# A change to a kernel

A Trainium2 kernel in Tile for eight cores. Each change is traced through the code before it is run; then its result is given, and at the end why.

## The inputs

From the reference program:

~~~python
kernel_name = 'mk_adaln_d1_jaxref_r8_c57417'
~~~

The reference program's inputs, by name, type and shape, before any split over the cores:

~~~text
L0_attn_x: bfloat16 [4, 512, 256]
L0_attn_wq_codes: bfloat16 [256, 2048]
L0_attn_wq_scales: bfloat16 [8, 2048]
L0_attn_bq: bfloat16 [2048]
L0_attn_wk_codes: bfloat16 [256, 2048]
L0_attn_wk_scales: bfloat16 [8, 2048]
L0_attn_bk: bfloat16 [2048]
L0_attn_wv_codes: bfloat16 [256, 2048]
L0_attn_wv_scales: bfloat16 [8, 2048]
L0_attn_bv: bfloat16 [2048]
L0_attn_wo_codes: bfloat16 [2048, 256]
L0_attn_wo_scales: bfloat16 [64, 256]
L0_attn_bo: bfloat16 [256]
L0_ffn_W: bfloat16 [256, 256]
L0_ffn_gate_w: bfloat16 [8, 256]
L0_ffn_A: bfloat16 [8, 16, 256]
L0_ffn_B: bfloat16 [8, 256, 16]
L0_c: bfloat16 [4, 256]
L0_wmod: bfloat16 [256, 1536]
~~~

## The kernel

This version passes the check below.

~~~python
import concourse.bass as bass
import concourse.tile as tile
from concourse import mybir
from concourse.libnrt import (
    PhysicalAddress,
    get_dma_mask_from_physical,
    logical_to_physical_core_id,
)
F32 = mybir.dt.float32
F16 = mybir.dt.float16
BF = mybir.dt.bfloat16
ALU = mybir.AluOpType
ACTF = mybir.ActivationFunctionType
AX = mybir.AxisListType.X
POOL = mybir.EngineType.Pool
SCALE = 1.0 / float(128.0**0.5)
HPB = ("core_a", "core_b")
def input_shard_spec():
    cols = (None, "hbm")
    return {
        "L0_attn_x": (HPB, None, None),
        "L0_attn_wq_codes": cols,
        "L0_attn_wk_codes": cols,
        "L0_attn_wv_codes": cols,
        "L0_attn_wq_scales": cols,
        "L0_attn_wk_scales": cols,
        "L0_attn_wv_scales": cols,
        "L0_attn_bq": ("hbm",),
        "L0_attn_bk": ("hbm",),
        "L0_attn_bv": ("hbm",),
        "L0_attn_wo_codes": ("hbm", None),
        "L0_attn_wo_scales": ("hbm", None),
        "L0_c": (HPB, None),
    }
def _peer(arm, rank):
    logical = arm.logical - arm.logical % 8 + rank
    phys = logical_to_physical_core_id(logical, arm.node_id_4, trn_type="TRN2")
    mask = get_dma_mask_from_physical(int(arm) % 128, phys)
    return PhysicalAddress.from_phys(phys, node_id=arm.node_id_4), mask
def kernel(tc: tile.TileContext, ins: dict, outs: list) -> None:
    nc = tc.nc
    out = outs[0]
    g = {k.replace("L0_attn_", "").replace("L0_", ""): v for k, v in ins.items()}
    with (
        tc.tile_pool(name="const", bufs=1) as cp,
        tc.tile_pool(name="work", bufs=2) as wp,
        tc.tile_pool(name="ps_s", bufs=3, space=bass.MemoryType.PSUM) as ps_s,
        tc.tile_pool(name="ps_t", bufs=2, space=bass.MemoryType.PSUM) as ps_t,
        tc.tile_pool(name="ps_o", bufs=1, space=bass.MemoryType.PSUM) as ps_o,
        tc.tile_pool(name="ps_ot", bufs=1, space=bass.MemoryType.PSUM) as ps_ot,
        tc.tile_pool(name="ps_y", bufs=1, space=bass.MemoryType.PSUM) as ps_y,
    ):
        ENG = mybir.EngineType
        x_sb = cp.tile([128, 4, 256], BF, name="x_sb")
        c2 = cp.tile([2, 128], BF, name="c2")
        wma = cp.tile([128, 2, 512], BF, name="wma")
        wmb = cp.tile([128, 2, 1024], BF, name="wmb")
        wmv = g["wmod"].rearrange("(j p) n -> p j n", p=128)
        codes = {}
        scb = {}
        w16 = {}
        for n in ("k", "q", "v"):
            codes[n] = cp.tile([128, 2, 1024], BF, name=f"codes_{n}")
            scb[n] = cp.tile([128, 1024], BF, name=f"scb_{n}")
            w16[n] = cp.tile([128, 2, 1024], F16, name=f"w16_{n}")
        def load_codes(eng, n):
            eng.dma_start(
                out=codes[n][:], in_=g[f"w{n}_codes"].rearrange("(p j) n -> p j n", j=2)
            )
        def load_scales(eng, n):
            eng.dma_start(
                out=scb[n][:],
                in_=g[f"w{n}_scales"][:, :].unsqueeze(1).broadcast_to([8, 16, 1024]),
            )
        def dequant(n, f):
            cs = slice(f * 512, f * 512 + 512)
            nc.vector.tensor_tensor(
                w16[n][:, :, cs], codes[n][:, :, cs],
                scb[n][:, cs].unsqueeze(1).broadcast_to([128, 2, 512]), op=ALU.mult,
            )
        def mod_cols(wm, first, name, step):
            pm = ps_y.tile([128, 256], F32, name="pm", tag="y")
            for m in range(4):
                lo = first + (m // 2) * 256
                if step == 2:
                    sl = slice(lo + m % 2, lo + 256, 2)
                else:
                    sl = slice(lo + (m % 2) * 128, lo + (m % 2) * 128 + 128)
                for j in range(2):
                    nc.tensor.matmul(
                        pm[:, m : m + 1], lhsT=wm[:, j, sl], rhs=silu[:, j : j + 1],
                        start=(j == 0), stop=(j == 1),
                    )
            t = cp.tile([128, 4], F32, name=name)
            nc.vector.tensor_copy(t[:, 0:2], pm[:, 0:2])
            nc.vector.tensor_scalar(t[:, 2:4], pm[:, 2:4], 1.0, None, op0=ALU.add)
            return t
        def stats(src, name):
            n = src.shape[1]
            st = wp.tile([128, n, 6], F32, name=f"st_{name}")
            mv = wp.tile([128, n, 2], F32, name=f"mv_{name}")
            for t in range(n):
                nc.vector.bn_stats(st[:, t], src[:, t])
            for t in range(n):
                nc.vector.bn_aggr(mv[:, t], st[:, t])
            rs = wp.tile([128, n], F32, name=f"rs_{name}")
            nc.scalar.activation(rs[:], mv[:, :, 1], ACTF.Ln, bias=eps[:], scale=1.0)
            nc.scalar.activation(rs[:], rs[:], ACTF.Exp, scale=-0.5)
            return mv, rs
        ones16 = cp.tile([128, 128], F16, name="ones16")
        eps = cp.tile([128, 1], F32, name="eps")
        ident = cp.tile([128, 128], F16, name="ident")
        identb = cp.tile([128, 128], BF, name="identb")
        c16 = cp.tile([2, 128], F16, name="c16")
        cc_ = cp.tile([128, 2], F32, name="cc_")
        en = cp.tile([128, 2], F32, name="en")
        silu = cp.tile([128, 2], F16, name="silu")
        xn = cp.tile([128, 4, 256], F16, name="xn")
        hT = cp.tile([128, 2, 512], F16, name="hT")
        V = cp.tile([128, 4, 8, 129], F16, name="V")
        codes_o = cp.tile([128, 8, 256], BF, name="codes_o")
        sco = cp.tile([128, 8, 256], BF, name="sco")
        x_own = cp.tile([128, 2, 256], BF, name="x_own")
        bo_sb = cp.tile([1, 256], BF, name="bo_sb")
        rows = cp.tile([24, 128], BF, name="rows")
        fw = cp.tile([128, 2, 256], BF, name="fw")
        fa = cp.tile([128, 256], BF, name="fa")
        fg = cp.tile([8, 256], BF, name="fg")
        fb = cp.tile([128, 2, 8, 16], BF, name="fb")
        cols = cp.tile([128, 24], F32, name="cols")
        bqs = cp.tile([128, 8], F32, name="bqs")
        bvc = cp.tile([128, 8], F16, name="bvc")
        silub = cp.tile([128, 2, 128], F16, name="silub")
        with tc.manual_schedule():
            xv = g["x"][0].rearrange("(t p) d -> p t d", p=128)
            nc.sync.dma_start(out=x_sb[:, 0:2], in_=xv[:, 0:2])
            nc.scalar.dma_start(out=c2[:], in_=g["c"][0, :].rearrange("(j p) -> j p", p=128))
            nc.sync.dma_start(out=x_sb[:, 2:4], in_=xv[:, 2:4])
            nc.scalar.dma_start(out=wma[:], in_=wmv[:, :, 0:512])
            load_codes(nc.sync, "k")
            load_scales(nc.sync, "k")
            nc.scalar.preload_act_table_set("natural_log_exp_and_others")
            par_a = nc.scalar.snap(nc.scalar.partition_id() % 2)
            load_codes(nc.sync, "q")
            load_scales(nc.sync, "q")
            load_codes(nc.sync, "v")
            load_scales(nc.sync, "v")
            nc.sync.dma_start(out=wmb[:], in_=wmv[:, :, 512:1536])
            nc.sync.dma_start(out=codes_o[:], in_=g["wo_codes"].rearrange("(h d) n -> d h n", d=128))
            scv = g["wo_scales"].rearrange("(h b) n -> b h n", b=4)
            for b in range(4):
                nc.sync.dma_start(
                    out=sco[b * 32 : b * 32 + 32], in_=scv[b].unsqueeze(0).broadcast_to([32, 8, 256])
                )
            nc.sync.dma_start(out=fw[:], in_=g["ffn_W"].rearrange("(j p) n -> p j n", p=128))
            nc.sync.dma_start(out=fa[:], in_=g["ffn_A"].rearrange("e r h -> (e r) h"))
            for j in range(2):
                nc.sync.dma_start(
                    out=fb[:, j],
                    in_=g["ffn_B"][:, j * 128 : (j + 1) * 128, :].rearrange("e p r -> p e r"),
                )
            nc.vector.memset(ones16[:], 1.0)
            nc.vector.memset(eps[:], 1e-5)
            nc.gpsimd.affine_select(
                out=ident[:], in_=ones16[:], compare_op=ALU.is_equal, fill=0.0, base=0,
                pattern=[[-1, 128]], channel_multiplier=1,
            )
            for i, b in enumerate(("bq", "bk", "bv")):
                nc.gpsimd.dma_start(
                    out=rows[8 * i : 8 * i + 8, :], in_=g[b].rearrange("(h d) -> h d", d=128)
                )
            par_v = nc.vector.snap(nc.vector.partition_id() % 2)
            par_g = nc.gpsimd.snap(nc.gpsimd.partition_id() % 2)
            nc.gpsimd.dma_start(
                out=x_own[:],
                in_=g["x"][0, bass.ds(par_g * 256, 256), :].rearrange("(t p) d -> p t d", p=128),
            )
            nc.gpsimd.dma_start(out=bo_sb[:], in_=g["bo"][None, :])
            nc.gpsimd.dma_start(out=fg[:], in_=g["ffn_gate_w"][:, :])
            nc.gpsimd.memset(V[:, :, :, 128:129], 1.0)
            mv, rs = stats(x_sb, "ln1")
            nc.vector.tensor_copy(c16[:], c2[:])
            pc = ps_ot.tile([128, 1024], F16, name="pc", tag="ot")
            nc.tensor.transpose(pc[:, 0:2], c16[:], ident[0:2, 0:2])
            nc.vector.tensor_copy(cc_[:], pc[:, 0:2])
            nc.vector.tensor_scalar(en[:], cc_[:], -1.0, 80.0, op0=ALU.mult, op1=ALU.min)
            nc.scalar.activation(en[:], en[:], ACTF.Exp)
            ph = ps_t.tile([128, 2, 512], F16, name="ph", tag="pt")
            for t in range(4):
                nc.vector.tensor_scalar(
                    xn[:, t], x_sb[:, t], mv[:, t, 0:1], rs[:, t : t + 1],
                    op0=ALU.subtract, op1=ALU.mult,
                )
                if t == 0:
                    nc.vector.tensor_scalar(en[:], en[:], 1.0, None, op0=ALU.add)
                if t == 1:
                    nc.vector.reciprocal(en[:], en[:])
                if t == 2:
                    nc.vector.tensor_tensor(silu[:], en[:], cc_[:], op=ALU.mult)
            for t in range(4):
                if t == 3:
                    moda = mod_cols(wma, 0, "moda", 2)
                for j in range(2):
                    nc.tensor.transpose(
                        ph[:, j, t * 128 : (t + 1) * 128], xn[:, t, j::2], ident[:]
                    )
            for hf in range(2):
                dst = slice(hf * 256, hf * 256 + 256)
                off_v, off_a = ((p * 256 if hf else (1 - p) * 256) for p in (par_v, par_a))
                nc.vector.tensor_scalar(
                    hT[:, 0, dst], ph[:, 0, bass.ds(off_v, 256)],
                    moda[:, 2:3], moda[:, 0:1], op0=ALU.mult, op1=ALU.add,
                )
                nc.scalar.activation(
                    hT[:, 1, dst], ph[:, 1, bass.ds(off_a, 256)], ACTF.Identity,
                    bias=moda[:, 1:2], scale=moda[:, 3:4],
                )
            dequant("k", 0)
            nc.vector.tensor_copy(identb[:], ident[:])
            pr = ps_ot.tile([128, 1024], BF, name="pr", tag="ot")
            nc.tensor.transpose(pr[:, 0:24], rows[:], identb[0:24, 0:24])
            nc.vector.tensor_copy(cols[:], pr[:, 0:24])
            nc.vector.tensor_scalar(bqs[:], cols[:, 0:8], SCALE, None, op0=ALU.mult)
            nc.vector.tensor_copy(bvc[:], cols[:, 16:24])
            dequant("q", 0)
            for j in range(2):
                nc.gpsimd.tensor_scalar(silub[:, j], ones16[:], silu[:, j : j + 1], None, op0=ALU.mult)
        gate = cp.tile([128, 512], F32, name="gate")
        ga16 = cp.tile([128, 256], F16, name="ga16")
        wo16 = cp.tile([128, 8, 256], F16, name="wo16")
        brow = cp.tile([1, 256], F16, name="brow")
        st8 = {}
        def gates():
            pg = ps_s.tile([128, 512], F32, name="pg", tag="s")
            for i, first in enumerate((0, 768)):
                for j in range(2):
                    nc.tensor.matmul(
                        pg[:, i * 256 : (i + 1) * 256], lhsT=silub[:, j],
                        rhs=wmb[:, j, first : first + 256], start=(j == 0), stop=(j == 1),
                    )
            gmag = wp.tile([128, 512], F32, name="gmag")
            nc.scalar.activation(gmag[:], pg[:], ACTF.Abs, scale=2.0)
            gsgn = wp.tile([128, 512], F32, name="gsgn")
            nc.vector.tensor_scalar(gsgn[:], pg[:], 0.0, 0.5, op0=ALU.is_ge, op1=ALU.subtract)
            nc.vector.scalar_tensor_tensor(
                gate[:], gmag[:], 0.5, gsgn[:], op0=ALU.max, op1=ALU.mult
            )
            nc.gpsimd.tensor_copy(ga16[:], gate[:, 0:256])
            st8["modb"] = mod_cols(wmb, 256, "modb", 1)
            wos = cp.tile([128, 8, 256], F16, name="wos")
            for q in range(4):
                sl = slice(2 * q, 2 * q + 2)
                nc.gpsimd.tensor_tensor(wos[:, sl], codes_o[:, sl], sco[:, sl], op=ALU.mult)
                nc.gpsimd.tensor_tensor(
                    wo16[:, sl], wos[:, sl], ga16[:].unsqueeze(1).broadcast_to([128, 2, 256]),
                    op=ALU.mult,
                )
        def bias_row():
            pb = ps_s.tile([128, 512], F32, name="pb", tag="s")
            for h in range(8):
                nc.tensor.matmul(
                    pb[0:1, 0:256], lhsT=bvc[:, h : h + 1], rhs=wo16[:, h], start=(h == 0), stop=(h == 7)
                )
            gbo = cp.tile([1, 256], F32, name="gbo")
            nc.vector.scalar_tensor_tensor(
                gbo[:], bo_sb[:], 0.5, gate[0:1, 0:256], op0=ALU.mult, op1=ALU.mult
            )
            nc.vector.tensor_tensor(brow[:], pb[0:1, 0:256], gbo[:], op=ALU.add)
        KT = cp.tile([128, 8, 512], F16, name="KT")
        QT = cp.tile([128, 8, 512], F16, name="QT")
        def proj(n, h):
            if True:
                p = ps_s.tile([128, 512], F32, name="pkq", tag="s")
                for j in range(2):
                    nc.tensor.matmul(
                        p[:], lhsT=w16[n][:, j, h * 128 : (h + 1) * 128], rhs=hT[:, j],
                        start=(j == 0), stop=(j == 1),
                    )
                if n == "k":
                    nc.scalar.activation(
                        KT[:, h], p[:], ACTF.Identity, bias=cols[:, 8 + h : 9 + h], scale=1.0
                    )
                else:
                    nc.scalar.activation(
                        QT[:, h], p[:], ACTF.Identity, bias=bqs[:, h : h + 1], scale=SCALE
                    )
        def proj_v(f, t):
            p = ps_t.tile([128, 512], F32, name="pv", tag="pt")
            for j in range(2):
                nc.tensor.matmul(
                    p[:], lhsT=hT[:, j, t * 128 : (t + 1) * 128],
                    rhs=w16["v"][:, j, f * 512 : (f + 1) * 512], start=(j == 0), stop=(j == 1),
                )
            nc.vector.tensor_copy(
                V[:, t, f * 4 : f * 4 + 4, 0:128], p[:].rearrange("p (h d) -> p h d", d=128)
            )
        U = {}
        def st_a(u):
            qt, hp = u
            d = U[u] = {}
            d["pexp"] = wp.tile([128, 2, 512], F16, name="pexp", bufs=3)
            nm = wp.tile([128, 2], F32, name="nm", bufs=4)
            d["s"] = []
            for i in range(2):
                h = hp * 2 + i
                s = ps_s.tile([128, 512], F32, name="s", tag="s")
                nc.tensor.matmul(
                    s[:], lhsT=QT[:, h, qt * 128 : (qt + 1) * 128], rhs=KT[:, h], start=True, stop=True
                )
                nc.vector.tensor_reduce(nm[:, i : i + 1], s[:], AX, ALU.max, negate=True)
                nc.scalar.activation(
                    d["pexp"][:, i], s[:], ACTF.Exp, bias=nm[:, i : i + 1], scale=1.0
                )
        def st_b(u):
            d = U[u]
            pt = ps_t.tile([128, 2, 512], F16, name="pt", tag="pt")
            for i in range(2):
                for j in range(4):
                    nc.tensor.transpose(
                        pt[:, i, j * 128 : (j + 1) * 128], d["pexp"][:, i, j * 128 : (j + 1) * 128], ident[:]
                    )
            d["ptsb"] = wp.tile([128, 2, 512], F16, name="ptsb", bufs=3)
            nc.vector.tensor_copy(d["ptsb"][:], pt[:])
        def st_c(u):
            qt, hp = u
            d = U[u]
            o = d["o"] = ps_o.tile([128, 2, 129], F32, name="o", tag="o")
            for i in range(2):
                h = hp * 2 + i
                for j in range(4):
                    nc.tensor.matmul(
                        o[:, i], lhsT=d["ptsb"][:, i, j * 128 : (j + 1) * 128], rhs=V[:, j, h],
                        start=(j == 0), stop=(j == 3),
                    )
            rc = d["rc"] = wp.tile([128, 2, 1], F32, name="rc", bufs=4)
            nc.vector.reciprocal(rc[:], o[:, :, 128:129])
            d["on"] = wp.tile([128, 2, 128], F16, name="on", bufs=3)
            if qt == 0:
                nc.vector.tensor_tensor(
                    d["on"][:], o[:, :, 0:128], rc[:].broadcast_to([128, 2, 128]), op=ALU.mult
                )
        def st_n(u):
            d = U[u]
            if u[0] > 0:
                for i in range(2):
                    nc.scalar.activation(
                        d["on"][:, i], d["o"][:, i, 0:128], ACTF.Copy, scale=d["rc"][:, i]
                    )
        def st_t(u):
            d = U[u]
            ot = d["ot"] = ps_ot.tile([128, 2, 128], F16, name="ot", tag="ot")
            for i in range(2):
                nc.tensor.transpose(ot[:, i], d["on"][:, i], ident[:])
        def st_e(u):
            d = U[u]
            d["osb"] = wp.tile([128, 2, 128], F16, name="osb", bufs=3)
            nc.scalar.activation(d["osb"][:], d["ot"][:], ACTF.Copy)
        Y = {}
        def st_y(u):
            qt, hp = u
            d = U.pop(u)
            if hp == 0:
                Y[qt] = ps_y.tile([128, 256], F32, name="y", tag="y")
            for i in range(2):
                nc.tensor.matmul(
                    Y[qt][:], lhsT=d["osb"][:, i], rhs=wo16[:, hp * 2 + i],
                    start=(hp == 0 and i == 0), stop=False,
                )
            if hp == 3:
                nc.tensor.matmul(Y[qt][:], lhsT=ones16[0:1, :], rhs=brow[:], start=False, stop=True)
        ysend = cp.tile([128, 2, 256], F32, name="ysend")
        recv = cp.tile([128, 2, 256], F32, name="recv")
        def ffn_weights():
            wall = cp.tile([128, 2, 392], F16, name="wall")
            bt = cp.tile([128, 256], F16, name="bt")
            for j in range(2):
                pf = ps_ot.tile([128, 1024], BF, name="pf", tag="ot")
                cs = slice(j * 128, (j + 1) * 128)
                for o_ in range(2):
                    nc.tensor.transpose(pf[:, o_ * 128 : (o_ + 1) * 128], fw[:, o_, cs], identb[:])
                nc.tensor.transpose(pf[:, 256:264], fg[:, cs], identb[0:8, 0:8])
                nc.tensor.transpose(pf[:, 264:392], fa[:, cs], identb[:])
                nc.tensor.transpose(
                    pf[:, 512:640], fb[:, j].rearrange("p e r -> p (e r)"), identb[:]
                )
                nc.vector.tensor_tensor(wall[:, j, 0:256], pf[:, 0:256], gate[:, 256:512], op=ALU.mult)
                nc.scalar.activation(wall[:, j, 256:392], pf[:, 256:392], ACTF.Copy)
                nc.vector.scalar_tensor_tensor(
                    bt[:, cs], pf[:, 512:640], 16.0, gate[:, 256 + j * 128 : 384 + j * 128],
                    op0=ALU.mult, op1=ALU.mult,
                )
            return wall, bt
        def ffn(t, yps, wall, bt, xr, x3):
            modb = st8["modb"]
            x2 = wp.tile([128, 1, 256], F32, name="x2")
            nc.vector.tensor_tensor(x2[:, 0], yps[:], xr[:, t], op=ALU.add)
            mv2, rs2 = stats(x2, "ln2")
            xn2 = wp.tile([128, 256], F16, name="xn2")
            nc.vector.tensor_scalar(
                xn2[:], x2[:, 0], mv2[:, 0, 0:1], rs2[:, 0:1], op0=ALU.subtract, op1=ALU.mult
            )
            p2 = ps_ot.tile([128, 2, 512], F16, name="p2", tag="ot")
            h2T = wp.tile([128, 2, 128], F16, name="h2T")
            for j in range(2):
                nc.tensor.transpose(p2[:, j, 0:128], xn2[:, j * 128 : (j + 1) * 128], ident[:])
            nc.vector.tensor_scalar(
                h2T[:, 0], p2[:, 0, 0:128], modb[:, 2:3], modb[:, 0:1], op0=ALU.mult, op1=ALU.add
            )
            nc.scalar.activation(
                h2T[:, 1], p2[:, 1, 0:128], ACTF.Identity, bias=modb[:, 1:2], scale=modb[:, 3:4]
            )
            f = ps_s.tile([128, 512], F32, name="f", tag="s")
            f1 = ps_y.tile([128, 256], F32, name="f1", tag="y")
            for j in range(2):
                nc.tensor.matmul(
                    f[:, 0:136], lhsT=h2T[:, j], rhs=wall[:, j, 256:392], start=(j == 0), stop=(j == 1)
                )
            for j in range(2):
                nc.tensor.matmul(
                    f1[:], lhsT=h2T[:, j], rhs=wall[:, j, 0:256], start=(j == 0), stop=False
                )
            m8 = wp.tile([128, 8], F32, name="m8")
            nc.vector.max(m8[:], f[:, 0:8])
            nm1 = wp.tile([128, 1], F32, name="nm1")
            nc.vector.tensor_scalar(nm1[:], m8[:, 0:1], -1.0, None, op0=ALU.mult)
            ex = wp.tile([128, 8], F32, name="ex")
            nc.scalar.activation(ex[:], f[:, 0:8], ACTF.Exp, bias=nm1[:], scale=1.0)
            em = wp.tile([128, 8], F32, name="em")
            ss = wp.tile([128, 1], F32, name="ss")
            nc.vector.scalar_tensor_tensor(
                em[:], f[:, 0:8], m8[:, 1:2], ex[:], op0=ALU.is_ge, op1=ALU.mult, accum_out=ss[:]
            )
            rss = wp.tile([128, 1], F32, name="rss")
            nc.vector.reciprocal(rss[:], ss[:])
            hw = wp.tile([128, 8, 16], F16, name="hw")
            nc.vector.scalar_tensor_tensor(
                hw[:], f[:, 8:136].rearrange("p (e r) -> p e r", r=16), rss[:],
                em[:].unsqueeze(2).broadcast_to([128, 8, 16]), op0=ALU.mult, op1=ALU.mult,
            )
            p3 = ps_ot.tile([128, 2, 512], F16, name="p3", tag="ot")
            nc.tensor.transpose(p3[:, 0, 0:128], hw[:].rearrange("p e r -> p (e r)"), ident[:])
            hwT = wp.tile([128, 128], F16, name="hwT")
            nc.vector.tensor_copy(hwT[:], p3[:, 0, 0:128])
            nc.tensor.matmul(f1[:], lhsT=hwT[:], rhs=bt[:], start=False, stop=True)
            nc.vector.tensor_tensor(x3[:], f1[:], x2[:, 0], op=ALU.add)
        gath = cp.tile([128, 2, 8, 256], BF, name="gath")
        with tc.collective(
            replica_groups=[list(range(8))], shared_outs=[recv[:], gath[:]], sems=4
        ) as cc:
            units = [(qt, hp) for qt in range(4) for hp in range(4)]
            nu = len(units)
            xr = cp.tile([128, 2, 256], F32, name="xr")
            def finish_tile(t):
                if t == 0:
                    nc.gpsimd.tensor_tensor(xr[:], recv[:], x_own[:], op=ALU.add)
                x3 = cp.tile([128, 256], BF, name=f"x3_{t}")
                ffn(t, Y[2 + t], st8["wall"], st8["bt"], xr, x3)
                inc = cc.remote_dma_broadcast_einops(
                    gath[:, t], x3[:], remote_sem=cc.sems[1 + t], repeat="R p f -> S p R f"
                )
                cc.wait_inc(cc.sems[1 + t], inc, acquire=[gath[:, t]])
            def send_half():
                for arm in tc.SwitchCoreId([POOL]):
                    pa, mask = _peer(arm, (arm.logical % 8) ^ 1)
                    cc.remote_dma(
                        recv[:], ysend[:], remote_sem=cc.sems[0], pid=pa.pnc,
                        routing_id=pa.rid, dma_engine_mask=mask,
                    )
                    cc.wait_inc(cc.sems[0], bin(mask).count("1"), acquire=[recv[:]])
            def on(k, f):
                if 0 <= k < nu:
                    f(units[k])
            def after_y(k):
                if 0 <= k < nu and units[k][1] == 3:
                    qt = units[k][0]
                    if qt < 2:
                        nc.scalar.activation(ysend[:, qt], Y[qt][:], ACTF.Copy)
                    if qt == 1:
                        send_half()
            def step(i):
                pr = i < 3
                on(i - 3, st_n)
                on(i, st_a)
                on(i - 1, st_b)
                on(i - 3, st_t)
                if pr:
                    proj("k", 2 * i + 2)
                if i == 0:
                    dequant("v", 0)
                    dequant("k", 1)
                    dequant("q", 1)
                on(i - 2, st_c)
                if pr:
                    proj("q", 2 * i + 2)
                if i < 4:
                    proj_v(i // 2, 2 * (i % 2))
                if i == 1:
                    dequant("v", 1)
                on(i - 3, st_e)
                if pr:
                    proj("k", 2 * i + 3)
                on(i - 4, st_y)
                if pr:
                    proj("q", 2 * i + 3)
                if i < 4:
                    proj_v(i // 2, 2 * (i % 2) + 1)
                if i == 1:
                    gates()
                if i == 5:
                    bias_row()
                if i == 9:
                    st8["wall"], st8["bt"] = ffn_weights()
                after_y(i - 4)
            with tc.manual_schedule():
                for h in range(2):
                    proj("k", h)
                    proj("q", h)
                for i in range(15):
                    step(i)
            for i in range(15, nu + 4):
                step(i)
                if i - 4 == 11:
                    finish_tile(0)
            finish_tile(1)
        ov = out[:, :, :].rearrange("b (h t p) d -> t p (b h) d", h=2, p=128)
        for t in range(2):
            nc.sync.dma_start(out=ov[t], in_=gath[:, t])
~~~

## The check

Each version is built for the chip and then run in the instruction-level simulator with its race detector on. The run must end, and the outputs must be finite and agree with the reference within bounds. A version can fail by a data race, a semaphore race, a deadlock, NaN or inf, wrong values, a read of memory that it has not written, or a refusal by the build. The simulator fills memory that was never written with NaN and refuses most reads of bytes that still belong to an earlier tile. Tile gives a tile its slot at its first write; tiles of one tag take their slots in the order in which the code first writes them, while other ready work may be reordered; a deadlock over slots is found when the kernel is built.

## Change 1, to the kernel above

~~~diff
--- before.py
+++ after.py
@@ -130,7 +130,6 @@
         cols = cp.tile([128, 24], F32, name="cols")
         bqs = cp.tile([128, 8], F32, name="bqs")
         bvc = cp.tile([128, 8], F16, name="bvc")
-        silub = cp.tile([128, 2, 128], F16, name="silub")
         with tc.manual_schedule():
             xv = g["x"][0].rearrange("(t p) d -> p t d", p=128)
             nc.sync.dma_start(out=x_sb[:, 0:2], in_=xv[:, 0:2])
@@ -146,18 +145,18 @@
             load_codes(nc.sync, "v")
             load_scales(nc.sync, "v")
             nc.sync.dma_start(out=wmb[:], in_=wmv[:, :, 512:1536])
+            nc.sync.dma_start(out=fw[:], in_=g["ffn_W"].rearrange("(j p) n -> p j n", p=128))
+            nc.sync.dma_start(out=fa[:], in_=g["ffn_A"].rearrange("e r h -> (e r) h"))
+            for j in range(2):
+                nc.sync.dma_start(
+                    out=fb[:, j],
+                    in_=g["ffn_B"][:, j * 128 : (j + 1) * 128, :].rearrange("e p r -> p e r"),
+                )
             nc.sync.dma_start(out=codes_o[:], in_=g["wo_codes"].rearrange("(h d) n -> d h n", d=128))
             scv = g["wo_scales"].rearrange("(h b) n -> b h n", b=4)
             for b in range(4):
                 nc.sync.dma_start(
                     out=sco[b * 32 : b * 32 + 32], in_=scv[b].unsqueeze(0).broadcast_to([32, 8, 256])
-                )
-            nc.sync.dma_start(out=fw[:], in_=g["ffn_W"].rearrange("(j p) n -> p j n", p=128))
-            nc.sync.dma_start(out=fa[:], in_=g["ffn_A"].rearrange("e r h -> (e r) h"))
-            for j in range(2):
-                nc.sync.dma_start(
-                    out=fb[:, j],
-                    in_=g["ffn_B"][:, j * 128 : (j + 1) * 128, :].rearrange("e p r -> p e r"),
                 )
             nc.vector.memset(ones16[:], 1.0)
             nc.vector.memset(eps[:], 1e-5)
@@ -185,7 +184,7 @@
             nc.vector.tensor_copy(cc_[:], pc[:, 0:2])
             nc.vector.tensor_scalar(en[:], cc_[:], -1.0, 80.0, op0=ALU.mult, op1=ALU.min)
             nc.scalar.activation(en[:], en[:], ACTF.Exp)
-            ph = ps_t.tile([128, 2, 512], F16, name="ph", tag="pt")
+            ph = [ps_t.tile([128, 512], F16, name=f"ph{j}", tag="pt") for j in range(2)]
             for t in range(4):
                 nc.vector.tensor_scalar(
                     xn[:, t], x_sb[:, t], mv[:, t, 0:1], rs[:, t : t + 1],
@@ -202,17 +201,17 @@
                     moda = mod_cols(wma, 0, "moda", 2)
                 for j in range(2):
                     nc.tensor.transpose(
-                        ph[:, j, t * 128 : (t + 1) * 128], xn[:, t, j::2], ident[:]
+                        ph[j][:, t * 128 : (t + 1) * 128], xn[:, t, j::2], ident[:]
                     )
             for hf in range(2):
                 dst = slice(hf * 256, hf * 256 + 256)
                 off_v, off_a = ((p * 256 if hf else (1 - p) * 256) for p in (par_v, par_a))
                 nc.vector.tensor_scalar(
-                    hT[:, 0, dst], ph[:, 0, bass.ds(off_v, 256)],
+                    hT[:, 0, dst], ph[0][:, bass.ds(off_v, 256)],
                     moda[:, 2:3], moda[:, 0:1], op0=ALU.mult, op1=ALU.add,
                 )
                 nc.scalar.activation(
-                    hT[:, 1, dst], ph[:, 1, bass.ds(off_a, 256)], ACTF.Identity,
+                    hT[:, 1, dst], ph[1][:, bass.ds(off_a, 256)], ACTF.Identity,
                     bias=moda[:, 1:2], scale=moda[:, 3:4],
                 )
             dequant("k", 0)
@@ -223,49 +222,78 @@
             nc.vector.tensor_scalar(bqs[:], cols[:, 0:8], SCALE, None, op0=ALU.mult)
             nc.vector.tensor_copy(bvc[:], cols[:, 16:24])
             dequant("q", 0)
-            for j in range(2):
-                nc.gpsimd.tensor_scalar(silub[:, j], ones16[:], silu[:, j : j + 1], None, op0=ALU.mult)
-        gate = cp.tile([128, 512], F32, name="gate")
+        mb = cp.tile([128, 4, 2], F32, name="mb")
+        modb = mb[:].rearrange("p a b -> p (a b)")[:, 2:6]
         ga16 = cp.tile([128, 256], F16, name="ga16")
+        wos = cp.tile([128, 8, 256], F16, name="wos")
         wo16 = cp.tile([128, 8, 256], F16, name="wo16")
         brow = cp.tile([1, 256], F16, name="brow")
-        st8 = {}
-        def gates():
-            pg = ps_s.tile([128, 512], F32, name="pg", tag="s")
-            for i, first in enumerate((0, 768)):
+        gbo = cp.tile([1, 256], F16, name="gbo")
+        half = cp.tile([1, 1], F16, name="half")
+        fws = cp.tile([128, 2, 256], F16, name="fws")
+        fas = cp.tile([128, 256], F16, name="fas")
+        fgs = cp.tile([8, 256], F16, name="fgs")
+        fbs = cp.tile([128, 2, 128], F16, name="fbs")
+        wall = cp.tile([128, 2, 520], F16, name="wall")
+        def mod_b():
+            pm = ps_y.tile([128, 256], F32, name="pmb", tag="y")
+            for m in range(8):
                 for j in range(2):
                     nc.tensor.matmul(
-                        pg[:, i * 256 : (i + 1) * 256], lhsT=silub[:, j],
-                        rhs=wmb[:, j, first : first + 256], start=(j == 0), stop=(j == 1),
-                    )
-            gmag = wp.tile([128, 512], F32, name="gmag")
-            nc.scalar.activation(gmag[:], pg[:], ACTF.Abs, scale=2.0)
-            gsgn = wp.tile([128, 512], F32, name="gsgn")
-            nc.vector.tensor_scalar(gsgn[:], pg[:], 0.0, 0.5, op0=ALU.is_ge, op1=ALU.subtract)
-            nc.vector.scalar_tensor_tensor(
-                gate[:], gmag[:], 0.5, gsgn[:], op0=ALU.max, op1=ALU.mult
-            )
-            nc.gpsimd.tensor_copy(ga16[:], gate[:, 0:256])
-            st8["modb"] = mod_cols(wmb, 256, "modb", 1)
-            wos = cp.tile([128, 8, 256], F16, name="wos")
-            for q in range(4):
-                sl = slice(2 * q, 2 * q + 2)
-                nc.gpsimd.tensor_tensor(wos[:, sl], codes_o[:, sl], sco[:, sl], op=ALU.mult)
-                nc.gpsimd.tensor_tensor(
-                    wo16[:, sl], wos[:, sl], ga16[:].unsqueeze(1).broadcast_to([128, 2, 256]),
-                    op=ALU.mult,
-                )
+                        pm[:, m : m + 1], lhsT=wmb[:, j, m * 128 : m * 128 + 128],
+                        rhs=silu[:, j : j + 1], start=(j == 0), stop=(j == 1),
+                    )
+            nc.vector.tensor_copy(mb[:], pm[:, 0:8].rearrange("p (a b) -> p a b", b=2))
+            nc.vector.tensor_scalar(mb[:, 2], mb[:, 2], 1.0, None, op0=ALU.add)
+            gg = mb[:, 0::3]
+            g2 = cp.tile([128, 2, 2], F32, name="g2")
+            sg = cp.tile([128, 2, 2], F32, name="sg")
+            nc.vector.tensor_scalar(sg[:], gg, 0.0, 0.5, op0=ALU.is_ge, op1=ALU.subtract)
+            nc.vector.tensor_scalar(g2[:], gg, 2.0, None, op0=ALU.mult)
+            nc.vector.scalar_tensor_tensor(g2[:], g2[:], -1.0, g2[:], op0=ALU.mult, op1=ALU.max)
+            nc.vector.scalar_tensor_tensor(gg, g2[:], 0.5, sg[:], op0=ALU.max, op1=ALU.mult)
+            dg = cp.tile([128, 2, 128], F16, name="dg")
+            for j in range(2):
+                nc.vector.tensor_scalar(dg[:, j], ident[:], mb[:, 0, j : j + 1], None, op0=ALU.mult)
+            pg = ps_y.tile([128, 256], F32, name="pg", tag="y")
+            nc.tensor.matmul(
+                pg[:], lhsT=ones16[:], rhs=dg[:].rearrange("p a b -> p (a b)"), start=True, stop=True
+            )
+            nc.scalar.activation(ga16[:], pg[:], ACTF.Copy)
+            for j in range(2):
+                nc.gpsimd.tensor_scalar(fws[:, j], fw[:, j], mb[:, 3, j : j + 1], None, op0=ALU.mult)
+                nc.gpsimd.tensor_scalar(
+                    fbs[:, j], fb[:, j].rearrange("p e r -> p (e r)"), mb[:, 3, j : j + 1], 16.0,
+                    op0=ALU.mult, op1=ALU.mult,
+                )
+            nc.gpsimd.tensor_copy(fas[:], fa[:])
+            nc.gpsimd.tensor_copy(fgs[:], fg[:])
+        def wo_first(q):
+            sl = slice(2 * q, 2 * q + 2)
+            nc.gpsimd.tensor_tensor(wos[:, sl], codes_o[:, sl], sco[:, sl], op=ALU.mult)
+        def wo_second(q):
+            sl = slice(2 * q, 2 * q + 2)
+            nc.gpsimd.tensor_tensor(
+                wo16[:, sl], wos[:, sl], ga16[:].unsqueeze(1).broadcast_to([128, 2, 256]),
+                op=ALU.mult,
+            )
         def bias_row():
             pb = ps_s.tile([128, 512], F32, name="pb", tag="s")
+            nc.tensor.matmul(pb[0:1, 0:256], lhsT=half[:], rhs=gbo[:], start=True, stop=False)
             for h in range(8):
                 nc.tensor.matmul(
-                    pb[0:1, 0:256], lhsT=bvc[:, h : h + 1], rhs=wo16[:, h], start=(h == 0), stop=(h == 7)
-                )
-            gbo = cp.tile([1, 256], F32, name="gbo")
-            nc.vector.scalar_tensor_tensor(
-                gbo[:], bo_sb[:], 0.5, gate[0:1, 0:256], op0=ALU.mult, op1=ALU.mult
-            )
-            nc.vector.tensor_tensor(brow[:], pb[0:1, 0:256], gbo[:], op=ALU.add)
+                    pb[0:1, 0:256], lhsT=bvc[:, h : h + 1], rhs=wo16[:, h], start=False, stop=(h == 7)
+                )
+            nc.scalar.activation(brow[:], pb[0:1, 0:256], ACTF.Copy)
+        def ffn_weights(j):
+            pf = ps_y.tile([128, 520], F16, name="pf", tag="y")
+            cs = slice(j * 128, (j + 1) * 128)
+            for o_ in range(2):
+                nc.tensor.transpose(pf[:, o_ * 128 : (o_ + 1) * 128], fws[:, o_, cs], ident[:])
+            nc.tensor.transpose(pf[:, 256:264], fgs[:, cs], ident[0:8, 0:8])
+            nc.tensor.transpose(pf[:, 264:392], fas[:, cs], ident[:])
+            nc.tensor.transpose(pf[:, 392:520], fbs[:, j], ident[:])
+            nc.vector.tensor_copy(wall[:, j], pf[:])
         KT = cp.tile([128, 8, 512], F16, name="KT")
         QT = cp.tile([128, 8, 512], F16, name="QT")
         def proj(n, h):
@@ -370,54 +398,39 @@
                 nc.tensor.matmul(Y[qt][:], lhsT=ones16[0:1, :], rhs=brow[:], start=False, stop=True)
         ysend = cp.tile([128, 2, 256], F32, name="ysend")
         recv = cp.tile([128, 2, 256], F32, name="recv")
-        def ffn_weights():
-            wall = cp.tile([128, 2, 392], F16, name="wall")
-            bt = cp.tile([128, 256], F16, name="bt")
-            for j in range(2):
-                pf = ps_ot.tile([128, 1024], BF, name="pf", tag="ot")
-                cs = slice(j * 128, (j + 1) * 128)
-                for o_ in range(2):
-                    nc.tensor.transpose(pf[:, o_ * 128 : (o_ + 1) * 128], fw[:, o_, cs], identb[:])
-                nc.tensor.transpose(pf[:, 256:264], fg[:, cs], identb[0:8, 0:8])
-                nc.tensor.transpose(pf[:, 264:392], fa[:, cs], identb[:])
-                nc.tensor.transpose(
-                    pf[:, 512:640], fb[:, j].rearrange("p e r -> p (e r)"), identb[:]
-                )
-                nc.vector.tensor_tensor(wall[:, j, 0:256], pf[:, 0:256], gate[:, 256:512], op=ALU.mult)
-                nc.scalar.activation(wall[:, j, 256:392], pf[:, 256:392], ACTF.Copy)
-                nc.vector.scalar_tensor_tensor(
-                    bt[:, cs], pf[:, 512:640], 16.0, gate[:, 256 + j * 128 : 384 + j * 128],
-                    op0=ALU.mult, op1=ALU.mult,
-                )
-            return wall, bt
-        def ffn(t, yps, wall, bt, xr, x3):
-            modb = st8["modb"]
-            x2 = wp.tile([128, 1, 256], F32, name="x2")
-            nc.vector.tensor_tensor(x2[:, 0], yps[:], xr[:, t], op=ALU.add)
+        F = {0: {}, 1: {}}
+        def ffn1(t):
+            d = F[t]
+            x2 = d["x2"] = wp.tile([128, 1, 256], F32, name="x2")
+            nc.vector.tensor_tensor(x2[:, 0], Y[2 + t][:], xr[:, t], op=ALU.add)
             mv2, rs2 = stats(x2, "ln2")
-            xn2 = wp.tile([128, 256], F16, name="xn2")
+            xn2 = d["xn2"] = wp.tile([128, 256], F16, name="xn2")
             nc.vector.tensor_scalar(
                 xn2[:], x2[:, 0], mv2[:, 0, 0:1], rs2[:, 0:1], op0=ALU.subtract, op1=ALU.mult
             )
-            p2 = ps_ot.tile([128, 2, 512], F16, name="p2", tag="ot")
-            h2T = wp.tile([128, 2, 128], F16, name="h2T")
-            for j in range(2):
-                nc.tensor.transpose(p2[:, j, 0:128], xn2[:, j * 128 : (j + 1) * 128], ident[:])
-            nc.vector.tensor_scalar(
-                h2T[:, 0], p2[:, 0, 0:128], modb[:, 2:3], modb[:, 0:1], op0=ALU.mult, op1=ALU.add
-            )
-            nc.scalar.activation(
-                h2T[:, 1], p2[:, 1, 0:128], ACTF.Identity, bias=modb[:, 1:2], scale=modb[:, 3:4]
-            )
+        def ffn2(t):
+            d = F[t]
+            p2 = ps_t.tile([128, 2, 512], F16, name="p2", tag="pt")
+            h2T = d["h2T"] = wp.tile([128, 2, 128], F16, name="h2T")
+            for j in range(2):
+                nc.tensor.transpose(p2[:, j, 0:128], d["xn2"][:, j * 128 : (j + 1) * 128], ident[:])
+            for j in range(2):
+                nc.vector.tensor_scalar(
+                    h2T[:, j], p2[:, j, 0:128], modb[:, 2 + j : 3 + j], modb[:, j : j + 1],
+                    op0=ALU.mult, op1=ALU.add,
+                )
+        def ffn3(t):
+            d = F[t]
+            h2T = d["h2T"]
             f = ps_s.tile([128, 512], F32, name="f", tag="s")
-            f1 = ps_y.tile([128, 256], F32, name="f1", tag="y")
+            f1 = d["f1"] = ps_s.tile([128, 512], F32, name="f1", tag="s")
             for j in range(2):
                 nc.tensor.matmul(
                     f[:, 0:136], lhsT=h2T[:, j], rhs=wall[:, j, 256:392], start=(j == 0), stop=(j == 1)
                 )
             for j in range(2):
                 nc.tensor.matmul(
-                    f1[:], lhsT=h2T[:, j], rhs=wall[:, j, 0:256], start=(j == 0), stop=False
+                    f1[:, 0:256], lhsT=h2T[:, j], rhs=wall[:, j, 0:256], start=(j == 0), stop=False
                 )
             m8 = wp.tile([128, 8], F32, name="m8")
             nc.vector.max(m8[:], f[:, 0:8])
@@ -432,17 +445,24 @@
             )
             rss = wp.tile([128, 1], F32, name="rss")
             nc.vector.reciprocal(rss[:], ss[:])
-            hw = wp.tile([128, 8, 16], F16, name="hw")
+            hw = d["hw"] = wp.tile([128, 8, 16], F16, name="hw")
             nc.vector.scalar_tensor_tensor(
                 hw[:], f[:, 8:136].rearrange("p (e r) -> p e r", r=16), rss[:],
                 em[:].unsqueeze(2).broadcast_to([128, 8, 16]), op0=ALU.mult, op1=ALU.mult,
             )
-            p3 = ps_ot.tile([128, 2, 512], F16, name="p3", tag="ot")
-            nc.tensor.transpose(p3[:, 0, 0:128], hw[:].rearrange("p e r -> p (e r)"), ident[:])
-            hwT = wp.tile([128, 128], F16, name="hwT")
+        def ffn4(t):
+            d = F[t]
+            p3 = ps_t.tile([128, 2, 512], F16, name="p3", tag="pt")
+            nc.tensor.transpose(p3[:, 0, 0:128], d["hw"][:].rearrange("p e r -> p (e r)"), ident[:])
+            hwT = d["hwT"] = wp.tile([128, 128], F16, name="hwT")
             nc.vector.tensor_copy(hwT[:], p3[:, 0, 0:128])
-            nc.tensor.matmul(f1[:], lhsT=hwT[:], rhs=bt[:], start=False, stop=True)
-            nc.vector.tensor_tensor(x3[:], f1[:], x2[:, 0], op=ALU.add)
+        def ffn5(t):
+            d = F[t]
+            nc.tensor.matmul(
+                d["f1"][:, 0:256], lhsT=d["hwT"][:], rhs=wall[:, :, 392:520], start=False, stop=True
+            )
+            x3 = d["x3"] = cp.tile([128, 256], BF, name=f"x3_{t}")
+            nc.vector.tensor_tensor(x3[:], d["f1"][:, 0:256], d["x2"][:, 0], op=ALU.add)
         gath = cp.tile([128, 2, 8, 256], BF, name="gath")
         with tc.collective(
             replica_groups=[list(range(8))], shared_outs=[recv[:], gath[:]], sems=4
@@ -450,13 +470,9 @@
             units = [(qt, hp) for qt in range(4) for hp in range(4)]
             nu = len(units)
             xr = cp.tile([128, 2, 256], F32, name="xr")
-            def finish_tile(t):
-                if t == 0:
-                    nc.gpsimd.tensor_tensor(xr[:], recv[:], x_own[:], op=ALU.add)
-                x3 = cp.tile([128, 256], BF, name=f"x3_{t}")
-                ffn(t, Y[2 + t], st8["wall"], st8["bt"], xr, x3)
+            def gather(t):
                 inc = cc.remote_dma_broadcast_einops(
-                    gath[:, t], x3[:], remote_sem=cc.sems[1 + t], repeat="R p f -> S p R f"
+                    gath[:, t], F[t]["x3"][:], remote_sem=cc.sems[1 + t], repeat="R p f -> S p R f"
                 )
                 cc.wait_inc(cc.sems[1 + t], inc, acquire=[gath[:, t]])
             def send_half():
@@ -504,24 +520,43 @@
                     proj("q", 2 * i + 3)
                 if i < 4:
                     proj_v(i // 2, 2 * (i % 2) + 1)
-                if i == 1:
-                    gates()
+                if i == 0:
+                    mod_b()
+                    nc.gpsimd.memset(half[:], 0.5)
+                    nc.gpsimd.tensor_tensor(gbo[:], bo_sb[:], ga16[0:1, :], op=ALU.mult)
+                    for q in range(4):
+                        wo_second(q)
+                if i in (2, 3):
+                    ffn_weights(i - 2)
                 if i == 5:
                     bias_row()
-                if i == 9:
-                    st8["wall"], st8["bt"] = ffn_weights()
+                if i == 12:
+                    nc.gpsimd.tensor_tensor(xr[:], recv[:], x_own[:], op=ALU.add)
+                if i == 15:
+                    ffn1(0)
+                if i == 16:
+                    ffn2(0)
+                if i == 17:
+                    ffn3(0)
+                if i == 18:
+                    ffn4(0)
                 after_y(i - 4)
             with tc.manual_schedule():
+                for q in range(4):
+                    wo_first(q)
                 for h in range(2):
                     proj("k", h)
                     proj("q", h)
-                for i in range(15):
+                for i in range(nu + 4):
                     step(i)
-            for i in range(15, nu + 4):
-                step(i)
-                if i - 4 == 11:
-                    finish_tile(0)
-            finish_tile(1)
+                ffn1(1)
+                ffn5(0)
+                gather(0)
+                ffn2(1)
+                ffn3(1)
+                ffn4(1)
+                ffn5(1)
+                gather(1)
         ov = out[:, :, :].rearrange("b (h t p) d -> t p (b h) d", h=2, p=128)
         for t in range(2):
             nc.sync.dma_start(out=ov[t], in_=gath[:, t])
~~~

### Trace

1. The diff, hunk by hunk.
- `silub` goes, with its two gpsimd writes.
- The sync DMAs of `fw`, `fa`, `fb` move ahead of `codes_o`, `sco`.
- `ph` becomes two [128, 512] F16 tiles, tag "pt" (2 slots); transposes and `hT` reads use `ph[j]`.
- `gates` and `gate` become `mod_b`, `mb`, `modb`, with PSUM tiles `pmb` and `pg` on tag "y" (1 slot). `wo_first` and `wo_second` split the weight work.
- `bias_row` starts with a K=1 matmul of `half` and `gbo`.
- `ffn_weights(j)` uses `pf` on tag "y" and writes `wall` [128, 2, 520].
- `ffn` splits into `ffn1`..`ffn5`; `p2`, `p3` move to "pt", `f1` to "s".
- `gather` replaces `finish_tile`; `xr` moves to step 12; all 20 steps and the tail run under `manual_schedule`.

2. `ph`. Each tile is 1024 bytes, so one bank; two tiles take both "pt" slots. No other "pt" tile is written before `hT` is complete: the next is `pv` in step 0, after both readers of `ph` in code order. DVE now reads one bank and ACT the other. Every transpose writes 128 elements at a multiple of 256 bytes, so the pair-of-slots rule of the Trainium skill's PSUM page is met. Closed.

3. Columns of `mb`. `wmb` holds `wmod` columns 512..1535. Group m takes local columns m*128..m*128+127, so m=0,1 is the first gate, 2,3 the shift, 4,5 the scale, 6,7 the second gate. The old code used 0 and 768 for gates, 256 for the shift and 512 for the scale: the same. `mb[:, 2]` is m=4,5, which gets +1. `modb` is flat columns 2:6, so `modb[:, j]` is the shift and `modb[:, 2 + j]` is 1+scale. The eight groups sit in one bank but each finishes (j=1) before the next `start`, so clearing bits harms no open group.

4. Gate arithmetic. `mb[:, 0::3]` picks a=0 and a=3. `sg` is ±0.5, taken before `gg` is overwritten. `g2` becomes 2x, then max(-2x, 2x)=|2x|, and `gg` then becomes max(|2x|, 0.5)*sg. The old `gmag` and `gsgn` gave the same. In-place operands coincide exactly, and all start at partition 0, so the two-quadrant hazard of VectorE does not arise.

5. Broadcast of the gate. `dg[:, j]` is `ident` times a [128, 1] F32 column, a diagonal. `ones16.T @ dg` puts gate[j*128+p] in column j*128+p of every row, so `ga16` has the old contents at F16. `pg` needs the "y" slot: `pmb` has one reader, the `tensor_copy` into `mb`, earlier on DVE than `dg`. No cycle there.

6. Is each GpSimd operand legal and written first? `fws`, `fbs`, `fas`, `fgs`, `wos`, `wo16`, `gbo`, `half` and their sources are SBUF; PSUM is touched by none. `codes_o`, `sco`, `fw`, `fa`, `fb` come from sync DMAs that wait on no compute; `fg`, `bo_sb` come from the gpsimd queue earlier. `wo_first` fills `wos` for all four q before step 0, and `wo_second` reads it after `ga16`. The Pool page warns of cross-core reads in consecutive instructions; every operand here stays on its own partitions (`ga16[0:1, :]` with `bo_sb` on partition 0), and Tile orders the rest.

7. `bias_row`. Old value: sum over h plus bo*0.5*gate. New: 0.5*`gbo` by a K=1 matmul with `start=True`, then eight matmuls with `start=False`, the last stopping. Both write partition 0, columns 0:256. TensorE completes matmuls in program order, and K=1 joining a K=128 group is a sum in one bank. Could K=1 and K=128 count as different row tiles? Both include row group 0, so they are not disjoint tiles running at once. `brow` is written in step 5 and first read in step 7.

8. `ffn_weights`. `fws[p, o_, n]` = W[o_*128+p, n] times gate2[o_*128+p], since `mb[:, 3, b]` is column 768+b*128+p. Transposed, it equals the old `wall` columns 0:256. `fbs[:, j]` carries 16*gate2[j*128+p], whose transpose gives the old `bt[:, cs]`. `pf` is F16 with F16 inputs and F16 identities, 1040 bytes, each part at an offset that is a multiple of 4 bytes (512, 528, 784). All 520 columns are written before the copy.

9. Tag "y" in order: moda's `pm`, `pmb`, `pg` (step 0), `pf` (steps 2, 3), Y[0] (first write in step 4), Y[1] (8), Y[2] (12), Y[3] (16). Step 3 runs `on(-1, st_y)`, nothing, before `ffn_weights(1)`. Y[0] is read at the end of step 7, Y[1] in step 11. Y[2] finishes in step 15 and `ffn1(0)` in that step reads it, before Y[3]'s first write in step 16. Y[3] finishes in step 19 and `ffn1(1)` follows. The old `f1` no longer competes for the slot. No deadlock.

10. Tag "s", three slots. The last `s` tiles are those of step 15. In step 17 `f` and `f1` take two; `f1(0)` lives until `ffn5(0)`. Then `ffn3(1)` writes another `f` and `f1`; `ffn5(0)` precedes it in code. Tag "pt": step 16 writes `pt` for unit 15 and then `p2`; step 18 `p3`; the tail reuses them after their DVE reads. `x2` has two buffers: x2(0) stays live through `ffn5(0)` while x2(1) takes the other. `hw`, `h2T`, `hwT` never need a third.

11. Engine order under `manual_schedule`. Pool: the send and its wait in step 11, `xr` in step 12, then only the gathers. DVE reaches `x2(0)` in step 15 and waits on `xr`, which waits on the peer's step 11 send. That send's data come only from Y[0], Y[1] of the peer, so no cycle between cores shows in the data. `ffn5(0)` needs `hwT` from step 18, on DVE before `ffn1(1)`. `gather(0)` is issued on every core before its own wait, so the wait is met; `ffn2(1)`..`ffn5(1)` use no Pool instruction. Semaphores keep their roles: sems[0], sems[1], sems[2], one stream each.

12. Is `rhs=wall[:, :, 392:520]` acceptable? It is [128, 2, 128] with steps 520 and 1, 256 columns, against an output of [128, 256]. Partition stays dim 0, later dims step within the row, and the count is 256 on both sides, j major, so columns land as `bt` did. How the builder compares the shapes is not printed; by element count it fits.

13. Leftover names. `gate`, `st8`, `silub`, `bt` and the old `ffn` have no remaining use. `xr` is bound before any step calls `ffn1`. SBUF drops: `gate`, `silub`, and the double-buffered `gmag`, `gsgn` exceed the small additions.

14. Weighing. No fault was found. The remaining risk is the 3-D moving operand in `ffn5`, closed by equal counts of 256 in the same order, and the tight "y" slot, closed by `ffn1(0)` standing in step 15 ahead of Y[3] in step 16. The forecast is a pass.

Verdict before the run: it passes the check (chance of passing: 82 in 100).

### Result

The version passed the check.

## Why change 1 passed

A near version read memory that it had not written, or went out of bounds:

~~~text
concourse.bass_interp.WorkerFailure: Worker process crashed during simulation: 1 (exit code 1), 2 (exit code 1), 3 (exit code 1), 4 (exit code 1), 5 (exit code 1), 6 (exit code 1), 7 (exit code 1), 8 (exit code 1)
Worker 1 raised RuntimeError: Attempt to read data for sbuf tensor recv_266 (id: 61) accessed memory that's uninitialized
(The other workers' errors are in this exception's `raised`, and on stderr.)
~~~

From that version to this one:

~~~diff
--- before.py
+++ after.py
@@ -531,5 +531,5 @@
                 if i == 5:
                     bias_row()
-                if i == 11:
+                if i == 12:
                     nc.gpsimd.tensor_tensor(xr[:], recv[:], x_own[:], op=ALU.add)
                 if i == 15:
~~~

The place most easily broken is the early read of `recv`. The change moves `nc.gpsimd.tensor_tensor(xr[:], recv[:], x_own[:], op=ALU.add)` out of `finish_tile` and into `step`, under `if i == 12:`. `recv` is filled only by the peer's `cc.remote_dma`, and the code ties a reader to it only through `cc.wait_inc(cc.sems[0], ..., acquire=[recv[:]])` in `send_half`.

That call executes nothing: it makes this core's later accesses of `recv` wait for the count. "Later" means later in the code. `send_half` runs from `after_y(i - 4)`, the last line of `step`, when `units[i - 4]` is (1, 3). That is unit 7, so i = 11. At i = 12 the add is traced after the call and waits.

The near version differs only in `if i == 11:`. There the add precedes `after_y(7)` in the same step, so no acquire covers it and no earlier line writes `recv`. Its message is "sbuf tensor recv_266 (id: 61) accessed memory that's uninitialized". The message does not name the reading instruction, but the add is the only line of the printed code that reads `recv`, and its step is all that differs between the two versions. In the starting kernel `finish_tile(0)` ran after step 15, well after the call.

The rule comes from the code and the settled meaning of `wait_inc`; the message agrees.

On a chip. No chip run of this version is shown, and a pass in the simulator leaves that open.

The trace in hindsight. The forecast was right. Step 11 decided it with "the send and its wait in step 11, `xr` in step 12", the correct order, but it never asked what one step earlier would do, and step 14 ranked `ffn5` and tag "y" as the risks instead.

Step 11 is false in listing "Pool: the send and its wait": here `cc.wait_inc` without `block_collective=True` executes nothing on Pool, and later accesses of the acquired `recv[:]` or `gath[:, t]` wait.

Step 12 rested on unprinted builder behaviour over the [128, 2, 128] operand; the pass settles that the build takes it with right values. The pass also settles the "y", "s" and "pt" slot orders of steps 9 and 10 for this build.

To carry over. When a read of a remotely written buffer is moved to an earlier loop step, find the trip and the line within it at which `wait_inc` with that buffer in `acquire=` is called, and check that the read still comes after it in code order.
